# Moving the softmax denominator matmuls of most head pairs from PSUM tensor O to G1, with the narrow schedule shifted to suit

A Trainium2 kernel in raw Bass, reviewed for correctness before it was run.

## The reference

~~~python
import numpy as np
import jax
import jax.numpy as jnp
def _softmax(x, axis=-1):
    return jax.nn.softmax(x, axis=axis)
def _gelu(x):
    return jax.nn.gelu(x, approximate=True)
def _silu(x):
    return jax.nn.silu(x)
def _sigmoid(x):
    return jax.nn.sigmoid(x)
def _layernorm(x, axis=-1, eps=1e-05):
    m = jnp.mean(x, axis=axis, keepdims=True)
    v = jnp.var(x, axis=axis, keepdims=True)
    return (x - m) / jnp.sqrt(v + eps)
def _scatter_add(tgt, idx, src, axis=0):
    return tgt.at[idx].add(src)
def _segment_sum(src, seg, n):
    return jax.ops.segment_sum(src, seg, n)
kernel_name = 'mk_cond_resid_d1_seqx_r2_c37050'
def setup_inputs(seed: int=0):
    np.random.seed(seed)
    _w = jnp.asarray
    def _rec_inputs():
        import jax
        import jax.numpy as jnp
        _rk = jax.random.key(seed)
        x = 7.22e-05 + 1 * jax.random.normal(jax.random.fold_in(_rk, 1), (8, 512, 1024), jnp.float32)
        _lenS = 512 - jax.random.randint(jax.random.fold_in(_rk, 7), (8,), 0, max(1, 512 // 4) + 1, jnp.int32)
        _lenS2 = 512 - jax.random.randint(jax.random.fold_in(_rk, 8), (8,), 0, max(1, 512 // 4) + 1, jnp.int32)
        cond_2048 = jax.random.bernoulli(jax.random.fold_in(_rk, 11), 0.5063, (8, 1024)).astype(jnp.float32)
        return (x, cond_2048)
    x, cond_2048 = _rec_inputs()
    def _L0_cond_setup():
        import jax, jax.numpy as jnp
        import numpy as np
        NH = 8
        NEG = -1e+30
        key = jax.random.key(seed)
        k1, k2, k3, k4 = jax.random.split(key, 4)
        B, D, T = (4, 512, 1024)
        x = jax.random.normal(k1, (B, D, T), dtype=jnp.float32)
        mask = jax.random.randint(k2, (B, T), 0, 2).astype(jnp.float32)
        lim = float(np.sqrt(6.0 / (D + D)))
        Wq = jax.random.uniform(k3, (D, D), dtype=jnp.float32, minval=-lim, maxval=lim)
        Wo = jax.random.uniform(k4, (D, D), dtype=jnp.float32, minval=-lim, maxval=lim)
        return {'x': x, 'mask': mask, 'Wq': Wq, 'Wo': Wo}
    _L0_cond_all = _L0_cond_setup()
    _L0_cond_in = {k: v for k, v in _L0_cond_all.items() if k in ('Wq', 'Wo')}
    del _L0_cond_all
    return {'x': x, 'cond_2048': cond_2048, 'L0_cond_Wq': _L0_cond_in['Wq'], 'L0_cond_Wo': _L0_cond_in['Wo']}
def reference(x, cond_2048, L0_cond_Wq, L0_cond_Wo):
    import jax
    import jax.numpy as jnp
    def _L0_cond_ref(x, mask, Wq, Wo):
        import jax, jax.numpy as jnp
        import numpy as np
        NH = 8
        NEG = -1e+30
        B, D, T = x.shape
        dk = D // NH
        scale = 1.0 / jnp.sqrt(jnp.asarray(dk, x.dtype))
        xt = jnp.transpose(x, (0, 2, 1))
        q = xt @ Wq.T
        qh = q.reshape(B, T, NH, dk).transpose(0, 2, 1, 3)
        scores = scale * jnp.einsum('bhqd,bhkd->bhqk', qh, qh)
        cmask = mask[:, None, None, :]
        rmask = mask[:, None, :, None]
        logits = (scores * cmask + (1.0 - cmask) * NEG) * rmask
        attn = jax.nn.softmax(logits, axis=-1)
        ctx = jnp.einsum('bhqk,bhkd->bhqd', attn, qh)
        ctx = ctx.transpose(0, 2, 1, 3).reshape(B, T, D)
        out = ctx @ Wo.T
        return jnp.transpose(out, (0, 2, 1))
    x = x + _L0_cond_ref(x, cond_2048, L0_cond_Wq, L0_cond_Wo)
    return x
_drawn_inputs = setup_inputs
def setup_inputs(seed=0):
    import zlib
    import numpy as np
    out = dict(_drawn_inputs(seed))
    spreads = {}
    factors = {}
    for name, (base, spread) in spreads.items():
        noise = np.random.default_rng([zlib.crc32(name.encode()), seed]).standard_normal(out[name].shape)
        drawn = base * np.exp(spread * noise) if base else spread * noise
        out[name] = jnp.asarray(drawn.astype(out[name].dtype))
    for name, factor in factors.items():
        out[name] = (out[name] * factor).astype(out[name].dtype)
    return out
~~~

## The kernel before

This version passed the check below.

Parts that the change does not touch are left out, as marked.

~~~python
from contextlib import ExitStack
import concourse.bass as bass
from concourse import mybir
F32 = mybir.dt.float32
F32R = mybir.dt.float32r
F16 = mybir.dt.float16
I32 = mybir.dt.int32
ALU = mybir.AluOpType
ACT = mybir.ActivationFunctionType
AX = mybir.AxisListType
P = 128
NB, D, T, NH, DK = 8, 512, 1024, 8, 64
NT = T // P
NC = D // P
NP = NH // 2
NG = NB * NP
SCALE = 1.0 / 8.0
NEG = -1e30
NARROW = 576
SEMS = ["wq", "wo", "mask", "iota", "consts", "counts", "prefix", "ready", "chain",
        "ones", "ones_m", "nat", "hot", "first_mm", "first", "wq_hi", "wo_hi", "w_lo", "idx",
        "part_mm", "part", "xbar_mm", "mh", "ml", "qb_mm", "qb", "qh", "ql", "const", "constd", "xadd",
# ... lines 23 to 36 left out
class Plan:
    def __init__(self, nc, sb, stack, tag, width, narrow):
        W = self.W = width
        KT = self.KT = -(-W // P)
        KW = self.KW = KT * P
# ... lines 42 to 46 left out
        WX = 2 * self.HQ
# ... lines 48 to 97 left out
        self.offq = t("offq", [1, W], F32) if narrow else None
        self.KS = DK + 3 if narrow else DK + 2
    def slot(self, b, kt):
        return b % 2 * NT + kt if self.narrow else kt
# ... lines 102 to 106 left out
        if self.narrow:
            return self.P4[e] if kt == self.KT - 1 else self.Pb[(8 * g + 2 * kt + e) % self.nP]
        return self.Pb[self.unit(g, kt, e) % self.nP]
    def p_before(self, g, kt, e):
        if self.narrow and kt == self.KT - 1:
            return g - 1, kt, e
        n = 8 if self.narrow else self.U
        g0, k = divmod(n * g + 2 * kt + e - self.nP, n)
        return g0, k // 2, k % 2
    def added(self, g, kt, e):
        return 2 * (self.KT - 1) * g + 2 * (kt - 1) + e + 1
    def fills(self, g):
        return g // (self.nM // 2) + 1
    def loaded(self, g):
        b, p = divmod(g, NP)
        return 96 * b + (64 if p < 2 else 96) if self.narrow else 48 * self.fills(g)
    def masked(self, b):
        return NP * b - 3 if self.narrow else NP * b - 1
    def part_bank(self, b):
        return 1 if self.narrow else 0
    def buf(self, g, e):
        return (2 * g + e) % self.nM
    def plane(self, i, n, lo, hi, rows):
        return self.M[i][rows, n * self.W + lo:n * self.W + hi]
    def planes(self, i, rows):
        return self.M[i][rows, 0:3 * self.W].rearrange("p (k n) -> p k n", k=3)
    def halves(self, ps):
        return ps[:, :].rearrange("p (a n) -> p a n", a=2)[:, :, 0:self.HW]
    def halves_q(self, ps):
        return ps[:, :].rearrange("p (a n) -> p a n", a=2)[:, :, 0:self.HQ]
    def halves_sb(self, t_):
        return t_[:, :].rearrange("p (a n) -> p a n", a=2)
def attention_kernel(nc: bass.Bass, xt: bass.AP, maskp: bass.AP, wqt: bass.AP, wot: bass.AP,
                     wqn: bass.AP, out: bass.AP, narrow: int = NARROW):
    with ExitStack() as ctx:
        def sb(name, shape, dt, stack=ctx):
            return stack.enter_context(nc.sbuf_tensor(name, shape, dt))
        S = {n: ctx.enter_context(nc.semaphore("s_" + n)) for n in SEMS}
        G0 = ctx.enter_context(nc.psum_tensor("G0", [P, 1024], F32))
        G1 = ctx.enter_context(nc.psum_tensor("G1", [P, 1024], F32))
        E = ctx.enter_context(nc.psum_tensor("E", [P, 1024], F32))
        O = ctx.enter_context(nc.psum_tensor("O", [P, 1024], F32))
        ident = sb("ident", [P, P], F32)
        ones = sb("ones", [P, P], F32)
        place = sb("place", [P, NB, NT], I32)
        token = sb("token", [P, NB, NT], I32)
        order_d = nc.dram_tensor("order", (NB * T, 1), I32, kind="Internal").ap()
# ... lines 154 to 186 left out
        READY, PLACED = 3, 5
        def sp_prepare(e):
# ... lines 189 to 191 left out
            for t in range(NT):
                e.dma_start(pn.xs[NT + t][:, :], xt[t * P:(t + 1) * P, :]).then_inc(S["nat"], 16)
        def pool_prepare(e):
            e.iota(iota_i[:, :], pattern=[[0, NB], [P, NT]], base=0, channel_multiplier=1).then_inc(S["iota"])
# ... lines 196 to 229 left out
        def dve_prepare(e):
# ... lines 231 to 248 left out
            step(e.reduce_max(top[:, :], G1[:, 0:NB], AX.X))
            e.tensor_copy(cnt[:, :], G1[:, 0:NB]).then_inc(S["ready"])
            settle()
            e.tensor_copy(flag[:, :], top[:, :]).then_inc(S["ready"])
# ... lines 253 to 286 left out
            e.tensor_copy(idx[:, 0, 5:6], G0[:, 512:513]).then_inc(S["first"])
            e.tensor_copy(idx[:, 0, 6:8], G1[:, :].rearrange("p (a n) -> p a n", a=2)[:, :, 0]).then_inc(S["first"])
        def sum_at(c, b):
            if c.narrow and b == 0:
# ... lines 291 to 295 left out
        class Pe:
            def __init__(self, e, c):
                self.e, self.w, self.c = e, Eng(e), c
                self.bank = [None, None]
            def take(self, i):
                if self.bank[i] is not None:
                    self.w.wait_ge(*self.bank[i])
            def fill(self, n):
                self.w.wait_ge(S["wq_hi"], 1)
# ... lines 305 to 391 left out
            def mx(self, g, k):
                e, w, c = self.e, self.w, self.c
                kt, h = c.units[k]
                z, r, R, ps = c.Z[h], h * c.rot, c.rows[kt], mx_banks(c, g, k)
                w.wait_ge(S["ones"], 1)
                w.wait_ge(S["z"], 2 * g + h + 1)
                if not c.narrow or g:
# ... lines 399 to 406 left out
            def mx_last(self, g):
                e, w, c = self.e, self.w, self.c
                R = c.rows[-1]
# ... lines 410 to 412 left out
                for f in range(2):
                    ins = e.matmul(G0[0:2 * R, 512 * f:512 * f + c.HW], c.Zs[:, c.W - R:c.W + R],
                                   c.Th[:, f * c.HW:(f + 1) * c.HW], start=True, stop=True)
                ins.then_inc(S["mx_mm"])
            def tb(self, g):
# ... lines 418 to 420 left out
            def s(self, g, kt, h):
# ... lines 422 to 426 left out
                k0, k1 = kt * P, kt * P + R
                for f in range(2):
                    if t:
                        w.wait_ge(S["exp"], 2 * t - 1 + f)
                    q0, q1 = f * c.HW, (f + 1) * c.HW
                    e.matmul(E[0:R, 512 * f:512 * f + c.HW], c.plane(i, 1, k0, k1, slice(0, c.KS)),
                             c.plane(i, 2, q0, q1, slice(0, c.KS)), start=True, stop=False)
                    ins = e.matmul(E[0:R, 512 * f:512 * f + c.HW], c.A[i][:, k0:k1],
                                   c.plane(i, 0, q0, q1, slice(0, P)), start=False, stop=True)
                    ins.then_inc(S["s_mm"])
            def pv(self, g, kt):
                e, w, c = self.e, self.w, self.c
                R = c.keys[kt]
                w.wait_ge(S["exp"], 2 * c.unit(g, kt, 1) + 2)
                w.wait_ge(S["v"], g + 1)
                if R == 65:
                    w.wait_ge(S["pad"], 2 * (g // NP + 1))
                if kt == 0 and g:
                    w.wait_ge(S["den"], g)
                for f in range(2):
                    for h in range(2):
                        ins = e.matmul(O[DK * h:DK * (h + 1), 512 * f:512 * f + c.HW],
                                       c.V[g % c.nV][0:R, kt, DK * h:DK * (h + 1)],
                                       c.p(g, kt, h)[0:R, f * c.HW:(f + 1) * c.HW],
                                       start=kt == 0, stop=kt == c.KT - 1)
                ins.then_inc(S["pv"])
            def den(self, g):
                e, w, c = self.e, self.w, self.c
                w.wait_ge(S["acc"], c.added(g, c.KT - 1, 1))
                w.wait_ge(S["num"], g + 1)
                for f in range(2):
                    for h in range(2):
                        ins = e.matmul(O[DK * h:DK * (h + 1), 512 * f:512 * f + c.HW], ones[:, 0:DK],
                                       c.acc[(2 * g + h) % c.nS][:, f * c.HW:(f + 1) * c.HW], start=True, stop=True)
                ins.then_inc(S["den_mm"])
            def y(self, b, n):
                e, w, c = self.e, self.w, self.c
                kt, i = c.tiles[n], c.y_bank[n]
                w.wait_ge(S["ctx_lo"], NP * (b + 1))
                w.wait_ge(S["w_lo"], 3)
                if c.narrow:
                    w.wait_ge(S["ql"], b + 1)
                self.take(i)
                m = 0
                for p in range(NP):
                    for cc, ww in ((c.ch, wo_h), (c.cl, wo_h), (c.ch, wo_l)):
                        ins = e.matmul(G1[:, 512 * i:512 * i + D], cc[:, p, kt * P:(kt + 1) * P], ww[:, p, :],
                                       start=m == 0, stop=m == 11)
                        m += 1
                ins.then_inc(S["y_mm"])
                self.bank[i] = (S["y"], c.KT * b + n + 1)
            def const_last(self, b):
                e, w, c = self.e, self.w, self.c
                w.wait_ge(S["ql"], b + 1)
                w.wait_ge(S["w_lo"], 3)
                w.wait_ge(S["nm"], NG)
                w.wait_ge(S["ctx_lo"], NP * b + 2)
                m = 0
# ... lines 485 to 489 left out
            def y_last(self, kt, pairs):
# ... lines 491 to 494 left out
                if kt in (2, 3):
                    w.wait_ge(S["exp"], 2 * c.U * NG)
                if kt == 4:
                    w.wait_ge(S["y"], c.KT * b + 1)
# ... lines 499 to 505 left out
            def den_last(self, last):
                e, w, c = self.e, self.w, self.c
                g = NG - 1
                if last:
                    w.wait_ge(S["exp"], 2 * c.U * NG)
                    w.wait_ge(S["pad"], 2 * NB)
                else:
# ... lines 513 to 524 left out
        class Act:
            def __init__(self, e, c):
                self.e, self.w, self.c = e, Eng(e), c
            def weights(self):
                e, w = self.e, self.w
                w.wait_ge(S["wq"], 16)
                e.activation(wq_h[:, :, :], wq_f[:, :, :], ACT.Copy).then_inc(S["wq_hi"])
                w.wait_ge(S["wo"], 16)
                e.activation(wo_h[:, :, :], wo_f[:, :, :], ACT.Copy).then_inc(S["wo_hi"])
            def x(self, b, n):
                e, w, c = self.e, self.w, self.c
                kt, i = c.tiles[n], c.x_bank[n]
                R = c.rows[kt]
# ... lines 538 to 542 left out
                part = G1[:, 512 * i:512 * i + D].rearrange("p (c n) -> p c n", c=NC)[:, :, 0:R]
                e.activation(c.xh[:, :, kt * P:kt * P + R], part, ACT.Copy).then_inc(S["xh"])
            def part(self, b):
                e, w, c = self.e, self.w, self.c
                w.wait_ge(S["part_mm"], b + 1)
                if b:
                    w.wait_ge(S["xbar_mm"], b)
                e.activation(c.xsum[:, :], sum_at(c, b)[0], ACT.Copy).then_inc(S["part"])
            def mean(self, b):
                e, w, c = self.e, self.w, self.c
# ... lines 553 to 559 left out
            def qbar(self, b):
# ... lines 561 to 564 left out
                e.activation(c.qb[:, b % 2, :, :], G1[:, 0:16].rearrange("p (k n) -> p k n", k=NP),
                             ACT.Copy).then_inc(S["qb"])
            def qb(self, g):
                e, w, c = self.e, self.w, self.c
                b, p = divmod(g, NP)
                w.wait_ge(S["tq"], g + 1)
                if b > 1:
                    w.wait_ge(S["ql"], b - 1)
                e.activation(c.qb[:, b % 2, p, 0:1], c.Tq[g % c.nQ][:, c.W:c.W + 1], ACT.Copy).then_inc(S["qb"])
            def pad(self, b, h):
                e, w, c = self.e, self.w, self.c
# ... lines 576 to 583 left out
            def offq(self, b):
                e, w, c = self.e, self.w, self.c
                w.wait_ge(S["km"], b + 1)
                if b:
                    for h in range(2):
                        w.wait_ge(S[f"m{c.buf(c.masked(b), h)}"], c.loaded(c.masked(b)))
                e.activation(c.offq[:, :], c.km[0:1, 0:c.W], ACT.Copy, scale=-NEG, bias=NEG).then_inc(S["offq"])
            def qh(self, b):
                e, w, c = self.e, self.w, self.c
# ... lines 593 to 595 left out
                e.activation(c.ch[:, :, c.W:c.KW], c.qb[:, b % 2, :, 0:1].to_broadcast([P, NP, c.KW - c.W]),
                             ACT.Copy).then_inc(S["qh"])
            def const(self, b):
                e, w, c = self.e, self.w, self.c
# ... lines 600 to 603 left out
                n = 512 * c.y_bank[0]
                e.activation(c.const[DK:P, :], G1[DK:P, n:n + D], ACT.Copy).then_inc(S["const"])
            def th(self, g):
                e, w, c = self.e, self.w, self.c
                w.wait_ge(S["tq"], g + 1)
                if g:
                    w.wait_ge(S["tl"], g)
                    w.wait_ge(S["mx_mm"], c.MU * g)
                    for h in range(2):
                        i = c.buf(g - 1, h)
                        w.wait_ge(S[f"m{i}"], c.loaded(g - 1))
                        w.wait_ge(S[f"a{i}"], 32 * c.fills(g - 1))
                e.activation(c.Th[:, :], c.Tq[g % c.nQ][:, 0:c.W], ACT.Copy).then_inc(S["th"])
            def z(self, g, h):
                e, w, c = self.e, self.w, self.c
                w.wait_ge(S["ones"], 1)
                w.wait_ge(S["tq"], g + 1)
                w.wait_ge(S["mx_mm"], c.MU * g)
                part, r = slice(DK * h, DK * h + DK), h * c.rot
                if r:
                    e.activation(c.Z[h][part, 0:r], c.Tq[g % c.nQ][part, c.W - r:c.W], ACT.Copy)
                e.activation(c.Z[h][part, r:], c.Tq[g % c.nQ][part, 0:c.W - r], ACT.Copy).then_inc(S["z"])
            def nm(self, g):
                e, w, c = self.e, self.w, self.c
                w.wait_ge(S["tb_mm"], g + 1)
                if g >= 2:
                    for h in range(2):
                        w.wait_ge(S[f"nmd{c.buf(g - 2, h)}"], c.nmd * c.fills(g - 2))
                e.activation(c.nm[g % 2][:, :], G0[0:c.MU, 0:P], ACT.Copy, scale=-1.0).then_inc(S["nm"])
            def exp(self, g, kt, h):
                e, w, c = self.e, self.w, self.c
# ... lines 635 to 640 left out
                    w.wait_ge(S["w_lo"], 3)
                for f in range(2):
                    w.wait_ge(S["s_mm"], 2 * t + 1 + f)
                    e.activation(c.p(g, kt, h)[0:R, f * c.HW:(f + 1) * c.HW], E[0:R, 512 * f:512 * f + c.HW], ACT.Exp,
                                 scale=SCALE).then_inc(S["exp"])
            def num(self, g):
                e, w, c = self.e, self.w, self.c
                w.wait_ge(S["pv"], c.KT * (g + 1))
                if g:
                    w.wait_ge(S["ctx_lo"], g)
                e.activation(c.halves_sb(c.cf), c.halves(O), ACT.Copy).then_inc(S["num"])
            def den(self, g):
                e, w, c = self.e, self.w, self.c
                w.wait_ge(S["den_mm"], g + 1)
                if g and c.narrow:
                    w.wait_ge(S["ctx"], g)
                elif g:
                    w.wait_ge(S["sel"], 3 * g)
                e.activation(c.halves_sb(c.rd), c.halves(O), ACT.Copy).then_inc(S["den"])
            def ctx(self, g):
                e, w, c = self.e, self.w, self.c
                b, p = divmod(g, NP)
                if c.narrow:
                    w.wait_ge(S["ctx"], g + 1)
                else:
                    w.wait_ge(S["sel"], 3 * (g + 1))
                if c.narrow and b:
                    w.wait_ge(S["y_mm"], c.KT * b)
                if not c.narrow:
                    w.wait_ge(S["q_mm"], NP * (b + 1))
                e.activation(c.ch[:, p, 0:c.W], c.cf[:, :], ACT.Copy).then_inc(S["ctx_hi"])
            def const_last(self, b):
                e, w, c = self.e, self.w, self.c
                w.wait_ge(S["const_mm"], 1)
                w.wait_ge(S["constd"], 16 * b)
                w.wait_ge(S["xadd"], len(c.last) * b)
                e.activation(c.const[DK:P, :], G0[DK:P, 0:D], ACT.Copy).then_inc(S["const"])
            def ctx_last(self, kt):
                e, w, c = self.e, self.w, self.c
                lo, hi = kt * P, min(c.W, kt * P + P)
                w.wait_ge(S["ctx"], NG + kt)
                w.wait_ge(S["y_mm"], c.KT * (NB - 1))
                e.activation(c.ch[:, NP - 1, lo:hi], c.cf[:, lo:hi], ACT.Copy).then_inc(S["ctx_hi"])
            def const_out(self, b):
                e, w, c = self.e, self.w, self.c
                w.wait_ge(S["const"], b + 1)
                e.dma_start(c.const[0:DK, :], c.const[DK:P, :]).then_inc(S["constd"], 16)
        class Dve:
            def __init__(self, e, c):
                self.e, self.w, self.c = e, Eng(e), c
            def begin(self):
                e, c = self.e, self.c
                for i in () if c.narrow else range(c.nM):
                    e.memset(c.M[i][DK:c.KS, c.W:2 * c.W + c.KW].bitcast(F32), 1.0)
                e.memset(c.Z[0][DK:P, :].bitcast(F32), 0.0)
                e.memset(c.Z[1][0:DK, :].bitcast(F32), 0.0)
                if c.narrow:
                    e.memset(c.km[:, c.W:], 1.0)
                e.memset(c.mx[:, :, :], 0.0).then_inc(S["ones"])
            def weights_q(self, lo, hi):
                self.w.wait_ge(S["wq_hi"], 1)
# ... lines 702 to 708 left out
            def x(self, b, n):
                e, w, c = self.e, self.w, self.c
                kt, i = c.tiles[n], c.x_bank[n]
                R = c.rows[kt]
# ... lines 713 to 766 left out
            def mx(self, g, k):
                e, w, c = self.e, self.w, self.c
                kt, h = c.units[k]
                R = c.rows[kt]
                w.wait_ge(S["mx_mm"], c.MU * g + k + 1)
                w.wait_ge(S["ones"], 1)
                if g >= 2 and k == 0:
                    w.wait_ge(S["tb_mm"], g - 1)
                n = h * (c.KT - 1 if c.narrow else c.KT) + kt
                e.reduce_max(c.mx[0:R, g % 2, n:n + 1], c.halves(mx_banks(c, g, k))[0:R], AX.XY).then_inc(S["mx"])
            def mx_last(self, g):
                e, w, c = self.e, self.w, self.c
                R = 2 * c.rows[-1]
                w.wait_ge(S["mx_mm"], c.MU * (g + 1))
                e.reduce_max(c.mx[0:R, g % 2, c.MU - 1:c.MU], c.halves(G0)[0:R], AX.XY).then_inc(S["mx"])
            def rd(self, g, i):
                e, w, c = self.e, self.w, self.c
                n = c.W // 8
                w.wait_ge(S["den"], g + 1)
                e.reciprocal(c.rd[:, i * n:(i + 1) * n], c.rd[:, i * n:(i + 1) * n]).then_inc(S["rd"])
            def ctx(self, g):
                e, w, c = self.e, self.w, self.c
                w.wait_ge(S["rd"], 8 * (g + 1))
                w.wait_ge(S["num"], g + 1)
                e.tensor_tensor(c.cf[:, :], c.cf[:, :], c.rd[:, :], ALU.mult).then_inc(S["ctx"])
            def ctx_lo(self, g):
                e, w, c = self.e, self.w, self.c
# ... lines 794 to 797 left out
            def rd_last(self, kt):
                e, w, c = self.e, self.w, self.c
                lo, hi = kt * P, min(c.W, kt * P + P)
                w.wait_ge(S["den_mm"], NG)
                for f in range(2):
                    n0, n1 = max(lo, f * c.HW), min(hi, (f + 1) * c.HW)
                    if n0 < n1:
                        q = 512 * f - f * c.HW
                        ins = e.reciprocal(c.rd[:, n0:n1], G1[:, q + n0:q + n1])
                ins.then_inc(S["rd"])
            def ctx_last(self, kt):
                e, w, c = self.e, self.w, self.c
                lo, hi = kt * P, min(c.W, kt * P + P)
                w.wait_ge(S["rd"], 8 * (NG - 1) + kt + 1)
                w.wait_ge(S["num"], NG)
                e.tensor_tensor(c.cf[:, lo:hi], c.cf[:, lo:hi], c.rd[:, lo:hi], ALU.mult).then_inc(S["ctx"])
            def ctx_lo_last(self, kt):
                e, w, c = self.e, self.w, self.c
                lo, hi = kt * P, min(c.W, kt * P + P)
                w.wait_ge(S["ctx_hi"], NG + kt)
                e.tensor_tensor(c.cl[:, NP - 1, lo:hi], c.cf[:, lo:hi], c.ch[:, NP - 1, lo:hi].bitcast(F32),
                                ALU.subtract).then_inc(S["ctx_lo"])
# ... lines 820 to 826 left out
            def sel(self, g):
# ... lines 828 to 831 left out
                e.tensor_tensor(c.cf[:, :], c.cf[:, :], c.km[:, :], ALU.mult).then_inc(S["sel"])
                e.tensor_scalar(c.rd[:, :], c.km[:, :], -1.0, 1.0, ALU.mult, ALU.add).then_inc(S["sel"])
                w.wait_ge(S["sel"], 3 * g + 2)
                e.scalar_tensor_tensor(out=c.cf[:, :], in0=c.rd[:, :], scalar=c.qb[:, b % 2, p, 0:1], in1=c.cf[:, :],
# ... lines 836 to 842 left out
            def y(self, b, n):
# ... lines 844 to 847 left out
                if n == 0 and c.narrow:
                    w.wait_ge(S["const"], b + 1)
                    w.wait_ge(S[f"x{c.slot(b, kt)}"], 16 * c.use(b, kt))
                e.tensor_tensor(x[:, :], G1[:, 512 * i:512 * i + D], x[:, :], ALU.add).then_inc(S["y"])
        class Pool:
            def __init__(self, e, c):
# ... lines 854 to 908 left out
        class Sp:
# ... lines 910 to 917 left out
            def nm(self, g, h):
                e, w, c = self.e, self.w, self.c
                i = c.buf(g, h)
                w.wait_ge(S["nm"], g + 1)
                w.wait_ge(S["ones_m" if c.narrow else "ones"], 1)
                if g >= c.nM // 2:
                    w.wait_ge(S["s_mm"], 2 * c.unit(g - c.nM // 2, c.KT - 1, h) + 2)
                K, R = c.MU // 2, c.rows[-1]
                e.dma_start(c.plane(i, 2, 0, K * P, slice(DK, DK + 1)).bitcast(F32),
                            c.nm[g % 2][h * K:(h + 1) * K, :].bitcast(F32)).then_inc(S[f"nmd{i}"], 16)
                if c.narrow:
                    e.dma_start(c.plane(i, 2, K * P, c.W, slice(DK, DK + 1)).bitcast(F32),
                                c.nm[g % 2][c.MU - 1:c.MU, h * R:(h + 1) * R].bitcast(F32)).then_inc(S[f"nmd{i}"], 16)
            def load(self, g, h):
                e, w, c = self.e, self.w, self.c
                i = c.buf(g, h)
                src = slice(DK * h, DK * h + DK)
                hi, lo = c.Th[src, :].bitcast(F32), c.Tl[src, :].bitcast(F32)
                g0 = g - c.nM // 2
                w.wait_ge(S["th"], g + 1)
                w.wait_ge(S["ones_m" if c.narrow else "ones"], 1)
                if g0 >= 0:
                    w.wait_ge(S["s_mm"], 2 * c.unit(g0, c.KT - 1, h) + 2)
                e.dma_start(c.planes(i, slice(0, DK)).bitcast(F32),
                            hi[:, None, :].to_broadcast([DK, 3, c.W])).then_inc(S[f"m{i}"], 16)
                e.dma_start(c.A[i][DK:P, :].bitcast(F32), hi).then_inc(S[f"a{i}"], 16)
                w.wait_ge(S["tl"], g + 1)
                e.dma_start(c.plane(i, 0, 0, c.W, slice(DK, P)).bitcast(F32), lo).then_inc(S[f"m{i}"], 16)
                e.dma_start(c.A[i][0:DK, :].bitcast(F32), lo).then_inc(S[f"a{i}"], 16)
                if not c.narrow or g % NP < 2:
                    w.wait_ge(S["off"], g // NP + 1)
                    e.dma_start(c.plane(i, 1, 0, c.W, slice(DK + 1, DK + 2)).bitcast(F32),
                                c.off[:, :]).then_inc(S[f"m{i}"], 16)
                if c.narrow and g % NP < 2:
                    w.wait_ge(S["offq"], g // NP + 1)
                    e.dma_start(c.plane(i, 2, 0, c.W, slice(DK + 2, DK + 3)).bitcast(F32),
                                c.offq[:, :]).then_inc(S[f"m{i}"], 16)
            def end(self):
                c = self.c
                for b in (NB - 2, NB - 1):
                    for kt in range(NT):
                        self.w.wait_ge(S[f"o{c.slot(b, kt)}"], 16 * c.use(b, kt))
        STEPS, LAST = range(-2, NG), NG - 1
        Q_PARTS = {0: (0, (0, 1)), 2: (0, (2, 3)), 3: (1, (0, 1)), 5: (1, (2, 3))}
        Q_MEAN = {2: (0, (0, 1)), 3: (0, (2, 3)), 5: (1, (0, 1)), 6: (1, (2, 3))}
        Q_LATE = {2: (0, (0, 1)), 3: (0, (2, 3)), 4: (1, (0, 1)), 5: (1, (2, 3))}
        PV_PARTS = {6: (0, 1), 8: (2, 3), 1: (4,)}
        DEN_AT, Z_AT, V_AT = 4, (7, 9), 8
        CTX_AT = (1, 0, 2, 1)
        MX_EARLY = {9: 0, 6: 7, 7: 8}
        MX_MID = {5: 6}
        MX_LATE = {0: 1, 1: 2, 2: 3, 3: 4, 4: 5}
        Y_PARTS = {(1, 1): (0, 1, 2, 3, 4)}
        RD_PARTS = {5: (0,), 6: (1, 2), 7: (3, 4, 5), 8: (6, 7)}
        RD_LAST = {5: (0, 1, 2), 6: (3, 4, 5), 7: (6, 7)}
        X_PARTS = {(1, 9): (0, 1), (2, 0): (2, 3), (2, 1): (4,)}
        X_FIRST = {0: (0, 1), 1: (2,), 2: (3, 4)}
        FILL = {9: 5}
        def here(g):
            return 0 <= g < NG
        def batch(b):
            return 0 <= b < NB
        def mx_units(g, j, parts):
            if parts is not MX_MID and g % NP == 2 and j < 2:
                parts = MX_LATE if parts is MX_EARLY else MX_EARLY
            g += 2 if j == 9 else 1
            return [(g, parts[j])] if j in parts and here(g) else []
        def mx(u, g, k):
            if k == pn.MU - 1:
                u.mx_last(g)
            else:
                u.mx(g, k)
        def q_part(g, j):
            parts = (Q_PARTS, Q_LATE, Q_MEAN if g > 0 else Q_LATE, Q_PARTS)[g % NP]
            return [parts[j]] if j in parts and here(g + 2) else []
        def pv_units(g, j):
            g0 = g if j >= 6 else g - 1
            return [(g0, kt) for kt in PV_PARTS.get(j, ())] if here(g0) else []
        def y_units(g, j):
            b, p = divmod(g, NP)
            return [(b - 1, n) for n in Y_PARTS.get((p, j), ())] if batch(b - 1) else []
        def x_units(g, j):
            b, p = divmod(g, NP)
            if g == -2:
                return [(0, n) for n in X_FIRST.get(j, ())]
            return [(b + 1, n) for n in X_PARTS.get((p, j), ())] if g > -2 and batch(b + 1) else []
        def mean_steps(g, j):
            b, p = divmod(g, NP)
# ... lines 1006 to 1009 left out
        def pe_narrow(e):
            u = Pe(e, pn)
            for g in STEPS:
                for j in range(10):
                    for k in mx_units(g, j, MX_EARLY):
                        mx(u, *k)
                    if g == -2:
                        for x in x_units(g, j):
                            u.fill(2 if x[1] else 4)
                            u.x(*x)
                        for b in mean_steps(g, j)[0]:
                            u.part(b)
                        for b in mean_steps(g, j)[1]:
                            u.mean(b)
                    for half, parts in q_part(g, j):
                        u.q(g + 2, half, parts[:1])
                    for k in mx_units(g, j, MX_MID):
                        mx(u, *k)
                    for half, parts in q_part(g, j):
                        u.q(g + 2, half, parts[1:])
                    if j == 7 and here(g + 2):
                        u.tv(g + 2)
                    if j == 8 and here(g + 1):
                        u.tb(g + 1)
                    if g == LAST and j == 2:
                        u.const_last(b)
                    if g == LAST and j in (3, 5):
                        u.y_last((5 - j) // 2, (0, 1))
                    for k in pv_units(g, j):
                        u.pv(*k)
                    if j == DEN_AT and here(g - 1):
                        u.den(g - 1)
                    if g > -2:
                        for x in x_units(g, j):
                            u.x(*x)
                        for b in mean_steps(g, j)[0]:
                            u.part(b)
                        for b in mean_steps(g, j)[1]:
                            u.mean(b)
                    for k in mx_units(g, j, MX_LATE):
                        mx(u, *k)
                    if g == -1 and j in FILL:
                        u.fill(FILL[j])
                    if here(g):
                        u.s(g, j // 2, j % 2)
                    for y in y_units(g, j):
                        u.y(*y)
            u.den_last(False)
            u.pv(LAST, pn.KT - 1)
            u.den_last(True)
            u.y_last(0, (2,))
            u.y_last(1, (2,))
            u.y_last(2, (0,))
            u.y_last(0, (3,))
            u.y_last(2, (1, 2))
            u.y_last(1, (3,))
            u.y_last(3, (0, 1, 2))
            u.y_last(2, (3,))
            u.y_last(4, (0, 1, 2))
            u.y_last(3, (3,))
            u.y_last(4, (3,))
        def act_narrow(e):
            u = Act(e, pn)
            u.weights()
            for g in STEPS:
                b, p = divmod(g, NP)
                for j in range(10):
                    if g == -2 and j == 5:
                        u.offq(0)
                    if j == DEN_AT + 1 and here(g - 1):
                        u.den(g - 1)
                    if p == 0 and batch(b) and j in (5, 6):
                        u.pad(b, j - 5)
                    if j == (7 if p == 2 and g > 0 else 6) and here(g + 2):
                        u.qb(g + 2)
                    if j == Z_AT[0] and here(g + 2):
                        u.z(g + 2, 0)
                    if j == 1 and here(g + 1):
                        u.th(g + 1)
                    if j == 8 and here(g + 1):
                        u.nm(g + 1)
                    if j == Z_AT[1] and here(g + 2):
                        u.z(g + 2, 1)
                    if j == CTX_AT[p] and here(g - 2):
                        u.ctx(g - 2)
                    if j == DEN_AT - 1 and here(g - 1):
                        u.num(g - 1)
                    if g == LAST and j == 8:
                        u.ctx(g - 1)
                    if g == LAST and j == 3:
                        u.const_last(b)
                        u.const_out(b)
                    for x in x_units(g, j):
                        u.x(*x)
                    for m_ in mean_steps(g, j)[0]:
                        u.part(m_)
                    for m_ in mean_steps(g, j)[1]:
                        u.mean(m_)
                    if p == 2 and batch(b) and j == 9:
                        u.qh(b)
                    if p == 2 and b >= 0 and batch(b + 1) and j == 5:
                        u.offq(b + 1)
                    if here(g):
                        u.exp(g, j // 2, j % 2)
                    for y in y_units(g, j):
                        if y[1] == 0:
                            u.const(y[0])
                            u.const_out(y[0])
            u.num(LAST)
            for kt in range(pn.KT):
                u.ctx_last(kt)
        def dve_narrow(e):
            u = Dve(e, pn)
            u.begin()
            u.weights_q(0, P)
            u.weights_q(P, D)
            for g in STEPS:
                b, p = divmod(g, NP)
                for j in range(10):
# ... lines 1129 to 1135 left out
                    for k in mx_units(g, j, MX_MID):
                        mx(u, *k)
                    if j == CTX_AT[p] and here(g - 2):
                        u.ctx(g - 2)
                    if g == -2:
                        for x in x_units(g, j):
                            u.x(*x)
                    for m_ in mean_steps(g, j)[1]:
                        u.ml(m_)
                    if g > -2:
                        for x in x_units(g, j):
                            u.x(*x)
                    for k in mx_units(g, j, MX_LATE):
                        mx(u, *k)
                    if j == CTX_AT[p] and here(g - 2):
                        u.ctx_lo(g - 2)
                    for y in y_units(g, j):
                        u.y(*y)
                    if j == V_AT and here(g + 2):
                        u.v(g + 2)
                    if j == (6 if p == 2 and g > 0 else 5) and here(g + 2):
                        u.tq(g + 2)
                    for i in (RD_LAST if g == LAST else RD_PARTS).get(j, ()) if here(g - 1) else ():
                        u.rd(g - 1, i)
                    if g == LAST and j == 7:
                        u.ctx(g - 1)
                    if g == LAST and j == 8:
                        u.ctx_lo(g - 1)
                    if j == 2 and here(g + 1):
                        u.tl(g + 1)
                    if p == 1 and b >= 0 and batch(b + 1) and j == 8:
                        u.km(b + 1)
                    if p == 2 and b >= 0 and batch(b + 1) and j == 8:
                        u.off(b + 1)
                    if p == 3 and batch(b) and j == 0:
                        u.ql(b)
            u.rd_last(0)
            u.ctx_last(0)
            u.rd_last(1)
            u.ctx_lo_last(0)
            u.ctx_last(1)
# ... lines 1177 to 1191 left out
        def pool_narrow(e):
            u = Pool(e, pn)
            for n in range(5):
                u.gather(0, pn.tiles[n])
# ... lines 1196 to 1383 left out
def kernel(**inputs):
# ... lines 1385 to 1400 left out
    args = [nc.dram_tensor(n, a.shape, _mybir.dt.from_np(a.dtype), kind="ExternalInput").ap()
            for n, a in arrays.items()]
    args.append(nc.dram_tensor("out", (NB * T, D), _mybir.dt.float32, kind="ExternalOutput").ap())
# ... lines 1404 to 1408 left out
~~~

## The change

The denominator matmuls shared PSUM tensor `O` with the PV product, so PV of the next head pair had to wait until both numerator and denominator had been copied out. The change puts the denominator in `G1` for every head pair where `den_apart(g)` holds, so that PV waits only for the numerator copy. In those steps the denominator is issued at slot 6, after the q projection has left `G1`. The V transposes, their evacuation and the reciprocals move one or two slots later to fit behind it.

~~~diff
--- before.py
+++ after.py
@@ -121,8 +121,10 @@
         b, p = divmod(g, NP)
         return 96 * b + (64 if p < 2 else 96) if self.narrow else 48 * self.fills(g)
     def masked(self, b):
         return NP * b - 3 if self.narrow else NP * b - 1
+    def den_apart(self, g):
+        return self.narrow and g % NP != 1 and g < NG - 2
     def part_bank(self, b):
         return 1 if self.narrow else 0
     def buf(self, g, e):
         return (2 * g + e) % self.nM
@@ -441,9 +443,9 @@
                 w.wait_ge(S["v"], g + 1)
                 if R == 65:
                     w.wait_ge(S["pad"], 2 * (g // NP + 1))
                 if kt == 0 and g:
-                    w.wait_ge(S["den"], g)
+                    w.wait_ge(S["num" if c.den_apart(g - 1) else "den"], g)
                 for f in range(2):
                     for h in range(2):
                         ins = e.matmul(O[DK * h:DK * (h + 1), 512 * f:512 * f + c.HW],
                                        c.V[g % c.nV][0:R, kt, DK * h:DK * (h + 1)],
@@ -451,13 +453,20 @@
                                        start=kt == 0, stop=kt == c.KT - 1)
                 ins.then_inc(S["pv"])
             def den(self, g):
                 e, w, c = self.e, self.w, self.c
+                to = O
                 w.wait_ge(S["acc"], c.added(g, c.KT - 1, 1))
-                w.wait_ge(S["num"], g + 1)
+                if c.den_apart(g):
+                    to = G1
+                    self.take(0)
+                    self.take(1)
+                    self.bank = [(S["den"], g + 1)] * 2
+                else:
+                    w.wait_ge(S["num"], g + 1)
                 for f in range(2):
                     for h in range(2):
-                        ins = e.matmul(O[DK * h:DK * (h + 1), 512 * f:512 * f + c.HW], ones[:, 0:DK],
+                        ins = e.matmul(to[DK * h:DK * (h + 1), 512 * f:512 * f + c.HW], ones[:, 0:DK],
                                        c.acc[(2 * g + h) % c.nS][:, f * c.HW:(f + 1) * c.HW], start=True, stop=True)
                 ins.then_inc(S["den_mm"])
             def y(self, b, n):
                 e, w, c = self.e, self.w, self.c
@@ -655,9 +664,9 @@
                 if g and c.narrow:
                     w.wait_ge(S["ctx"], g)
                 elif g:
                     w.wait_ge(S["sel"], 3 * g)
-                e.activation(c.halves_sb(c.rd), c.halves(O), ACT.Copy).then_inc(S["den"])
+                e.activation(c.halves_sb(c.rd), c.halves(G1 if c.den_apart(g) else O), ACT.Copy).then_inc(S["den"])
             def ctx(self, g):
                 e, w, c = self.e, self.w, self.c
                 b, p = divmod(g, NP)
                 if c.narrow:
@@ -961,23 +970,26 @@
         Q_PARTS = {0: (0, (0, 1)), 2: (0, (2, 3)), 3: (1, (0, 1)), 5: (1, (2, 3))}
         Q_MEAN = {2: (0, (0, 1)), 3: (0, (2, 3)), 5: (1, (0, 1)), 6: (1, (2, 3))}
         Q_LATE = {2: (0, (0, 1)), 3: (0, (2, 3)), 4: (1, (0, 1)), 5: (1, (2, 3))}
         PV_PARTS = {6: (0, 1), 8: (2, 3), 1: (4,)}
-        DEN_AT, Z_AT, V_AT = 4, (7, 9), 8
+        Z_AT = (7, 9)
+        NUM_AT, DEN_AT, TV_AT, V_AT = 3, (4, 6), (7, 8), (8, 9)
         CTX_AT = (1, 0, 2, 1)
         MX_EARLY = {9: 0, 6: 7, 7: 8}
         MX_MID = {5: 6}
         MX_LATE = {0: 1, 1: 2, 2: 3, 3: 4, 4: 5}
         Y_PARTS = {(1, 1): (0, 1, 2, 3, 4)}
-        RD_PARTS = {5: (0,), 6: (1, 2), 7: (3, 4, 5), 8: (6, 7)}
+        RD_PARTS = ({5: (0,), 6: (1, 2), 7: (3, 4, 5), 8: (6, 7)}, {7: (0, 1, 2), 8: (3, 4, 5), 9: (6, 7)})
         RD_LAST = {5: (0, 1, 2), 6: (3, 4, 5), 7: (6, 7)}
         X_PARTS = {(1, 9): (0, 1), (2, 0): (2, 3), (2, 1): (4,)}
         X_FIRST = {0: (0, 1), 1: (2,), 2: (3, 4)}
         FILL = {9: 5}
         def here(g):
             return 0 <= g < NG
         def batch(b):
             return 0 <= b < NB
+        def apart(g):
+            return int(g > 0 and pn.den_apart(g - 1))
         def mx_units(g, j, parts):
             if parts is not MX_MID and g % NP == 2 and j < 2:
                 parts = MX_LATE if parts is MX_EARLY else MX_EARLY
             g += 2 if j == 9 else 1
@@ -1026,9 +1038,9 @@
                     for k in mx_units(g, j, MX_MID):
                         mx(u, *k)
                     for half, parts in q_part(g, j):
                         u.q(g + 2, half, parts[1:])
-                    if j == 7 and here(g + 2):
+                    if j == TV_AT[apart(g)] and here(g + 2):
                         u.tv(g + 2)
                     if j == 8 and here(g + 1):
                         u.tb(g + 1)
                     if g == LAST and j == 2:
@@ -1036,9 +1048,9 @@
                     if g == LAST and j in (3, 5):
                         u.y_last((5 - j) // 2, (0, 1))
                     for k in pv_units(g, j):
                         u.pv(*k)
-                    if j == DEN_AT and here(g - 1):
+                    if j == DEN_AT[apart(g)] and here(g - 1):
                         u.den(g - 1)
                     if g > -2:
                         for x in x_units(g, j):
                             u.x(*x)
@@ -1075,9 +1087,9 @@
                 b, p = divmod(g, NP)
                 for j in range(10):
                     if g == -2 and j == 5:
                         u.offq(0)
-                    if j == DEN_AT + 1 and here(g - 1):
+                    if j == DEN_AT[apart(g)] + 1 and here(g - 1):
                         u.den(g - 1)
                     if p == 0 and batch(b) and j in (5, 6):
                         u.pad(b, j - 5)
                     if j == (7 if p == 2 and g > 0 else 6) and here(g + 2):
@@ -1091,9 +1103,9 @@
                     if j == Z_AT[1] and here(g + 2):
                         u.z(g + 2, 1)
                     if j == CTX_AT[p] and here(g - 2):
                         u.ctx(g - 2)
-                    if j == DEN_AT - 1 and here(g - 1):
+                    if j == NUM_AT and here(g - 1):
                         u.num(g - 1)
                     if g == LAST and j == 8:
                         u.ctx(g - 1)
                     if g == LAST and j == 3:
@@ -1150,13 +1162,13 @@
                     if j == CTX_AT[p] and here(g - 2):
                         u.ctx_lo(g - 2)
                     for y in y_units(g, j):
                         u.y(*y)
-                    if j == V_AT and here(g + 2):
+                    if j == V_AT[apart(g)] and here(g + 2):
                         u.v(g + 2)
                     if j == (6 if p == 2 and g > 0 else 5) and here(g + 2):
                         u.tq(g + 2)
-                    for i in (RD_LAST if g == LAST else RD_PARTS).get(j, ()) if here(g - 1) else ():
+                    for i in (RD_LAST if g == LAST else RD_PARTS[apart(g)]).get(j, ()) if here(g - 1) else ():
                         u.rd(g - 1, i)
                     if g == LAST and j == 7:
                         u.ctx(g - 1)
                     if g == LAST and j == 8:
~~~

## The check

The check is the build for the chip, then a run in the instruction-level simulator with its race detector on. The run must end, and the outputs must be finite and agree with the reference within bounds. The ways it can end:

A. it passes
B. a data race: two accesses to the same memory (SBUF, PSUM or DRAM) that nothing orders, a PSUM bank conflict among them
C. a semaphore race: a wait that different increments can meet, or an increment or clear that is not ordered with a wait and can change what the wait sees
D. deadlock or hang: instructions wait on each other for ever, whether the build finds the cycle, the simulator stops, or the run times out
E. NaN or inf turns up in an output or on the way
F. wrong values: finite, but they differ from the reference by more than the check allows
G. a read of memory that was never written or still holds another tile's data, or an access out of bounds
H. the build refuses the kernel: no space, an operand or instruction that the hardware rules do not allow, or a check of the builder such as low-precision accumulation
I. the chip stops the program with an error

## The review, before the run

**Buffer O.** PV writes it, ScalarE `num` reads it, and `den` uses it only in non-apart steps. `pv` at kt 0 waits `S["num" if c.den_apart(g - 1) else "den"], g`. If `den(g-1)` is in `G1`, `num >= g` covers the only reader of `O`. Otherwise `den >= g` implies both reads are done. Safe.

**G1 under den.** `take(0)` and `take(1)` wait for the previous occupants. `self.bank = [(S["den"], g + 1)] * 2` makes the next writer wait for the ScalarE copy, the (g+1)-th `den` increment. ScalarE and PE choose the tensor by the same predicate. The two heads write partitions 0-63 and 64-127, which are different quadrants, so their start flags do not clear each other (the Trainium skill, "PSUM — Partial Sum Buffer").

**q accumulation.** Half 1 is open over slots 3-5 for p = 0 and 3, and slots 4-5 for p = 1. `den` at slot 6 comes after it. With p = 2, `Q_MEAN` ends at slot 6, but `den_apart` excludes g-1 ≡ 1 mod 4, so that step keeps slot 4 and `O`. Safe.

**rd and cf.** ScalarE `den(g)` waits `ctx >= g`. The new `RD_PARTS[1]` still names all eight pieces, so `rd >= 8 * (g + 1)` is met. Reciprocals start at slot 7, and ScalarE's `den` is at slot 7. Safe.

**acc.** Its release moves from slot 4 to slot 6. The ring size `nS` is hidden. A ring of four or more would be comfortable.

**End of the run.** Steps 30 and 31 have `apart` = 0 because g-1 = 29 is ≡ 1 and 30 is not below NG-2 = 30. `den_last` in `G1` is therefore untouched.

**tv, v and x in G1: least trust.** The bodies of `tv` and PE `x` are hidden, but the layout leaves little choice. V has five blocks of 128 columns, 640 fp32 values, which needs two banks. `E` carries scores, `O` holds PV from slot 6, and `G0` has an mx unit or `tb` in every slot. That leaves both banks of `G1`, released by VectorE's `v`. Moving `tv` behind `den` fits this reading.

Now take step g = 1 (b = 0, p = 1). `apart(1)` = `den_apart(0)` = 1.
- PE slot 6: `den(0)` takes both `G1` banks.
- PE slot 8: `tv(3)` waits `den >= 1`, writes `G1`, and leaves the banks owed to `v >= 4`.
- PE slot 9: `X_PARTS[(1, 9)]` issues `x(1, 0)` and `x(1, 1)`. These write `G1[:, 512 * i ...]`, so they must wait `v >= 4`.
- ScalarE slot 9: `x(1, 0)` waits for that PE result before it increments `xh`.
- VectorE slot 9: `for x in x_units(g, j): u.x(*x)` comes before `if j == V_AT[apart(g)] and here(g + 2): u.v(g + 2)`. The low-part subtraction of `x(1, 0)` needs the PE result and `xh`.

PE waits for `v(3)`. VectorE would issue `v(3)` only after `x(1, 0)` and `x(1, 1)`. Those wait for PE. The queues are in order, so this is a cycle.

The old code had `tv` at slot 7 and `v` at slot 8, so `v` always preceded the slot-9 x units. For p = 0 and 3, slot 9 has no x unit, and `v` is issued before any next-step `G1` user on VectorE. Only p = 1 fails, first at g = 1.

The cycle would be absent only if `tv` used no bank that x(·,0) or x(·,1) uses. Five transposed blocks make that unlikely.

**Numerics, shapes, dtypes.** The same matmuls and same `halves` view are used on a tensor of the same size. Nothing new.

Chances: A 0.11, B 0.04, C 0.01, D 0.79, E 0.01, F 0.02, G 0.01, H 0.01, I 0.00.

Forecast: D.

## The result

The version deadlocked.

~~~text
DeadlockException: Deadlock detected!
simulate(): machine quiescent with 35 timeline(s) still parked — deadlock:
  core 0 I-14970: parked on SemWait { wait: SyncWait { sync_type: semaphore, id: 131, ant_name: Some("s_xt_mm"), wait_mode: sem_ge_imm, wait_value: Some(6), wait_reg: None }, receive_overhead_ns: 4 }
  core 0 I-21078: parked on SemWait { wait: SyncWait { sync_type: semaphore, id: 132, ant_name: Some("s_xh"), wait_mode: sem_ge_imm, wait_value: Some(6), wait_reg: None }, receive_overhead_ns: 7 }
  core 0 I-21080: parked on DeviceAcquire { device: Engine { engine: DVE, component: WAIT_STAGE }, role: OTHER, parts: DeviceParts { mask: 65535, mode: 0 } }
  core 0 I-21082: parked on DeviceAcquire { device: Engine { engine: DVE, component: WAIT_STAGE }, role: OTHER, parts: DeviceParts { mask: 65535, mode: 0 } }
  core 0 I-27263: parked on SemWait { wait: SyncWait { sync_type: semaphore, id: 150, ant_name: Some("s_exp"), wait_mode: sem_ge_imm, wait_value: Some(40), wait_reg: None }, receive_overhead_ns: 8 }
  core 0 I-28705: parked on SemWait { wait: SyncWait { sync_type: semaphore, id: 139, ant_name: Some("s_th"), wait_mode: sem_ge_imm, wait_value: Some(4), wait_reg: None }, receive_overhead_ns: 0 }
  core 0 I-612: parked on DeviceAcquire { device: Engine { engine: PE, component: WAIT_STAGE }, role: OTHER, parts: DeviceParts { mask: 65535, mode: 0 } }
  core 0 I-612: parked on SemWait { wait: SyncWait { sync_type: semaphore, id: 143, ant_name: Some("s_v"), wait_mode: sem_ge_imm, wait_value: Some(4), wait_reg: None }, receive_overhead_ns: 29 }
  core 0 I-613: parked on DeviceAcquire { device: Engine { engine: PE, component: WAIT_STAGE }, role: OTHER, parts: DeviceParts { mask: 65535, mode: 0 } }
  core 0 I-614: parked on DeviceAcquire { device: Engine { engine: PE, component: WAIT_STAGE }, role: OTHER, parts: DeviceParts { mask: 65535, mode: 0 } }
  core 0 I-615: parked on DeviceAcquire { device: Engine { engine: PE, component: WAIT_STAGE }, role: OTHER, parts: DeviceParts { mask: 65535, mode: 0 } }
  core 0 I-617: parked on DeviceAcquire { device: Engine { engine: PE, component: WAIT_STAGE }, role: OTHER, parts: DeviceParts { mask: 65535, mode: 0 } }
  core 0 I-618: parked on DeviceAcquire { device: Engine { engine: PE, component: WAIT_STAGE }, role: OTHER, parts: DeviceParts { mask: 65535, mode: 0 } }
  core 0 I-619: parked on DeviceAcquire { device: Engine { engine: PE, component: WAIT_STAGE }, role: OTHER, parts: DeviceParts { mask: 65535, mode: 0 } }
[cut]
~~~

## The repair

A later version passed the same check. Against the failing version:

~~~diff
--- before.py
+++ after.py
@@ -966,19 +966,19 @@
                 for b in (NB - 2, NB - 1):
                     for kt in range(NT):
                         self.w.wait_ge(S[f"o{c.slot(b, kt)}"], 16 * c.use(b, kt))
         STEPS, LAST = range(-2, NG), NG - 1
         Q_PARTS = {0: (0, (0, 1)), 2: (0, (2, 3)), 3: (1, (0, 1)), 5: (1, (2, 3))}
         Q_MEAN = {2: (0, (0, 1)), 3: (0, (2, 3)), 5: (1, (0, 1)), 6: (1, (2, 3))}
         Q_LATE = {2: (0, (0, 1)), 3: (0, (2, 3)), 4: (1, (0, 1)), 5: (1, (2, 3))}
         PV_PARTS = {6: (0, 1), 8: (2, 3), 1: (4,)}
         Z_AT = (7, 9)
-        NUM_AT, DEN_AT, TV_AT, V_AT = 3, (4, 6), (7, 8), (8, 9)
+        NUM_AT, DEN_AT, TV_AT, V_AT = 3, (4, 6), (7, 8), 8
         CTX_AT = (1, 0, 2, 1)
         MX_EARLY = {9: 0, 6: 7, 7: 8}
         MX_MID = {5: 6}
         MX_LATE = {0: 1, 1: 2, 2: 3, 3: 4, 4: 5}
         Y_PARTS = {(1, 1): (0, 1, 2, 3, 4)}
         RD_PARTS = ({5: (0,), 6: (1, 2), 7: (3, 4, 5), 8: (6, 7)}, {7: (0, 1, 2), 8: (3, 4, 5), 9: (6, 7)})
         RD_LAST = {5: (0, 1, 2), 6: (3, 4, 5), 7: (6, 7)}
         X_PARTS = {(1, 9): (0, 1), (2, 0): (2, 3), (2, 1): (4,)}
         X_FIRST = {0: (0, 1), 1: (2,), 2: (3, 4)}
@@ -1157,19 +1157,19 @@
                     if g > -2:
                         for x in x_units(g, j):
                             u.x(*x)
                     for k in mx_units(g, j, MX_LATE):
                         mx(u, *k)
                     if j == CTX_AT[p] and here(g - 2):
                         u.ctx_lo(g - 2)
                     for y in y_units(g, j):
                         u.y(*y)
-                    if j == V_AT[apart(g)] and here(g + 2):
+                    if j == V_AT and here(g + 2):
                         u.v(g + 2)
                     if j == (6 if p == 2 and g > 0 else 5) and here(g + 2):
                         u.tq(g + 2)
                     for i in (RD_LAST if g == LAST else RD_PARTS[apart(g)]).get(j, ()) if here(g - 1) else ():
                         u.rd(g - 1, i)
                     if g == LAST and j == 7:
                         u.ctx(g - 1)
                     if g == LAST and j == 8:
                         u.ctx_lo(g - 1)
~~~

## Which parts matter

Each of these was run through the same check:

- only the part of the repair at lines 1166 to 1166 (from `if j == V_AT[apart(g)] and here(g + 2):`) of the failing version: deadlocked, as before

## Why

**Code order on VectorE.** In slot 9 of step g = 1 the waiter comes first in `dve_narrow`. The loop `for x in x_units(g, j): u.x(*x)` runs for `X_PARTS[(1, 9)] = (0, 1)`. The holder comes later in the same trip: `if j == V_AT[apart(g)] and here(g + 2): u.v(g + 2)`. `apart(1)` is `den_apart(0)`, which is 1, so `V_AT[1]` is 9 and `v(3)` sits behind `x(1, 0)` and `x(1, 1)`.

**Code order on PE.** `tv(3)` is issued in slot 8 (`TV_AT[1]`), and `x(1, 0)` in slot 9. PE `x` writes into `G1`, as the ScalarE reader `G1[:, 512 * i:512 * i + D]` shows.

**The cycle, against the message.**
- PE is parked on `s_v` at 4. `pv` waits `S["v"], g + 1`, so the count is one per head pair and 4 means `v(3)`. PE cannot have reached `pv` of head pair 3, since `x(1, 0)` has not completed, so this is a wait for the bank that `tv(3)` filled.
- `s_xt_mm` at 6 is unmet. Batch 0 has five x units (`X_FIRST`), so the sixth is `x(1, 0)`, if each unit counts once.
- `s_xh` at 6 is unmet. `Act.x` increments it once per unit, so the sixth is again `x(1, 0)`. Instructions with neighbouring numbers are queued at the DVE wait stage, so the waiter is most likely VectorE's `x(1, 0)`.
- VectorE therefore waits for ScalarE, ScalarE for PE, and PE for `v(3)`, which is still behind the waiter on VectorE.

Two more lines fit. `exp` adds two per call and ten calls per step, so 40 is the last call of step 1. `act_narrow` issues that call after `x` in slot 9. `s_th` at 4 is `th(3)`, which ScalarE reaches only in step 2.

**Where it recurs.** The pattern exists wherever p = 1 and a next batch exists: g = 1, 5, ..., 25. The first one stops the run.

**The repair.** `V_AT` becomes 8 for all steps, and the test becomes `if j == V_AT and here(g + 2)`. `v(3)` then precedes slot 9's x units on VectorE. `tv` may stay in slot 8, because PE's way to it needs `den` from ScalarE's slot 7 and nothing that VectorE issues after `v`. This is a cure: the order on the queue changes, no wait is dropped, and the repaired version passed. `DEN_AT`, `TV_AT`, `RD_PARTS`, `den_apart` and the move to `G1` are unchanged and are not at fault in themselves.

**The partial run.** The test line alone still deadlocked, but it does not count against this account. With `V_AT` still `(8, 9)`, `j == V_AT` compares an integer with a tuple and is never true, so this line never issues `v`. The constant alone would subscript an integer (not run). The two lines are one change.

**Not settled.** The bodies of `tv`, `v` and PE `x` are left out. PE may be parked at `x(1, 0)` itself or at an earlier slot-9 matmul that needs the same bank; the mx unit comes before x there, and its bank choice is left out. VectorE's own slot-9 mx unit comes before its x, so its wait on `s_xh` speaks for `x(1, 0)`. Which engine waits for `s_exp` is not printed.

## On a chip

The chip would hang as well. The waits form a cycle across in-order queues: "TensorE: Matmul & The Clock Gate" in the Trainium skill says that ScalarE and VectorE are strict FIFO and that TensorE pulls only weight loads ahead, so nothing could bring `v(3)` before `x(1, 0)`. No run on a chip is shown.

## The review in hindsight

The review forecast D and named the cycle that the tool's report fits: PE waiting for `v >= 4`, `x(1, 0)` (the sixth x unit) not done, and `v(3)` behind `x(1, 0)` on VectorE in slot 9 of g = 1.

The deciding step was to read one slot of `dve_narrow` in code order and set the position of `for x in x_units(g, j): u.x(*x)` against that of the `v` line. Equal slot numbers did not settle the matter; the order inside the slot did. It then tried the residues of p and found that only p = 1 has x units in slot 9.

That `tv` fills `G1` was inferred by excluding `E`, `O` and `G0`, and it was marked as an inference. The `s_v` wait on PE agrees with it. The review held that PE's wait belongs to x itself; the report does not separate x from an earlier slot-9 user of the same bank, but the cycle does not depend on that.

## What to carry to other kernels

When a producer, or the instruction that frees its buffer, moves to a later slot of a hand-written schedule, list every later user of that buffer, and check that the instruction which frees the buffer still comes before those users' dependants on the freeing engine's own queue. Read the order inside a slot, not only the slot number: here `v` in slot 9 stood after x in slot 9. Do this for each residue of the loop index, since the collision existed only where p = 1. When a constant changes between a tuple and a number, change its uses with it, or a comparison can silently become false.
